# A change to a kernel

A Trainium2 kernel in raw Bass. Each change is traced through the code before it is run; then its result is given, and at the end why.

## The inputs

From the reference program:

~~~python
kernel_name = 'mk_gnn_preln_d2_gnn_r8_8da96c'
~~~

The reference program's inputs, by name, type and shape:

~~~text
x: float32 [1250, 512]
src: int32 [21250]
dst: int32 [21250]
edge_attr_20: float32 [21250, 20]
edge_attr_3: float32 [21250, 3]
edge_weight: float32 [21250]
L0_gnn_W_in2f_s: float32 [128, 128]
L0_gnn_W_in2f_v: float32 [128, 128]
L0_gnn_Wf1: float32 [20, 128]
L0_gnn_bf1: float32 [128]
L0_gnn_Wf2: float32 [128, 768]
L0_gnn_bf2: float32 [768]
L0_gnn_W1_s: float32 [256, 128]
L0_gnn_W1_v: float32 [256, 128]
L0_gnn_W2_s: float32 [128, 128]
L0_gnn_W2_v: float32 [128, 128]
L1_gnn_W1: float32 [128, 512]
L1_gnn_b1: float32 [128]
L1_gnn_W2: float32 [64, 128]
L1_gnn_b2: float32 [64]
L1_gnn_Wd1: float32 [128, 64]
L1_gnn_bd1: float32 [128]
L1_gnn_Wd2: float32 [256, 128]
L1_gnn_bd2: float32 [256]
L1_gnn_Wd3: float32 [512, 256]
L1_gnn_bd3: float32 [512]
~~~

## The kernel

This version passes the check below. Parts that the changes do not touch are left out, as marked.

~~~python
from contextlib import ExitStack
import numpy as np
import concourse.bass as bass
import concourse.mybir as mybir
F32 = mybir.dt.float32
BF16 = mybir.dt.bfloat16
F16 = mybir.dt.float16
I32 = mybir.dt.int32
U32 = mybir.dt.uint32
ALU = mybir.AluOpType
ACT = mybir.ActivationFunctionType
AX_X = mybir.AxisListType.X
P = 128
N = 1250
NB = (N + P - 1) // P
NPAD = NB * P
# ... lines 17 to 19 left out
SW = 64
SB = NPAD // SW
HALF = NPAD // 2
# ... lines 23 to 27 left out
D = 512
C = 128
RBF = 20
RW = 32
CO, SRCL, KEYS, KEYD, DST = 20, 24, 25, 26, 27
# ... lines 33 to 38 left out
BC = 10
BATCHES = EC // BC
assert BATCHES % 2 == 1 and EC % BC == 0
def gnn_kernel(nc, a, out):
    ctx = ExitStack()
    with ctx:
        def sem(name):
            return ctx.enter_context(nc.semaphore(name))
        def keep(name, shape, dt):
            return ctx.enter_context(nc.sbuf_tensor(name, shape, dt))
        rec_dram = nc.dram_tensor("rec_dram", [E + 1, RW], F32).ap()
        node_dram = nc.dram_tensor("node_dram", [NPAD, D], F32).ap()
        AGG = keep("AGG", [P, SB, D], F32)
        AT = keep("AT", [P, SB, HALF], F32)
        X = keep("X", [P, NB, D], F32)
        EIDX = keep("EIDX", [P, NTX], U32)
        FLUSH = keep("FLUSH", [1, NT // UN], I32)
        BLOCK = keep("BLOCK", [1, NT + 1], I32)
        ident = keep("ident", [P, P], F32)
        onesf = keep("onesf", [P, P], F32)
# ... lines 59 to 63 left out
        w1s = keep("w1s", [P, 2, C], F32)
        w1v = keep("w1v", [P, 2, C], F32)
        w2s = keep("w2s", [P, C], F32)
        w2v = keep("w2v", [P, C], F32)
        w1T = keep("w1T", [P, 4, P], F32)
        w2T = keep("w2T", [P, SW], F32)
        wd1T = keep("wd1T", [P, P], F32)
        wd2T = keep("wd2T", [P, 2 * P], F32)
        wd3T = keep("wd3T", [P, 2, D], F32)
        b1c = keep("b1c", [P, 1], F32)
        b2c = keep("b2c", [P, 1], F32)
        bd1c = keep("bd1c", [P, 1], F32)
        bd2c = keep("bd2c", [P, 2], F32)
        bd3r = keep("bd3r", [P, D], F32)
        epsc = keep("epsc", [P, 1], F32)
        halfc = keep("halfc", [P, 1], F32)
# ... lines 80 to 84 left out
def spread(ap, axis, n):
    shape = list(ap.shape)
    shape[axis] = n
    return ap.broadcast_to(shape)
class Chain:
    def __init__(self, engine, semaphore):
        self.engine, self.semaphore, self.count = engine, semaphore, 0
    def link(self, instruction):
        self.count += 1
        instruction.then_inc(self.semaphore, 1)
        self.engine.wait_ge(self.semaphore, self.count)
def prologue(nc, a, k):
    AGG, AT, X, EIDX, FLUSH = k["AGG"], k["AT"], k["X"], k["EIDX"], k["FLUSH"]
    ident, onesf = k["ident"], k["onesf"]
    rec_dram, node_dram = k["rec_dram"], k["node_dram"]
    w2p, bias3, ones3, wf1 = k["w2p"], k["bias3"], k["ones3"], k["wf1"]
    with ExitStack() as ctx:
        def sb(name, shape, dt):
            return ctx.enter_context(nc.sbuf_tensor("sort_" + name, shape, dt))
        def ps(name, shape, dt=F32):
            return ctx.enter_context(nc.psum_tensor("sort_" + name, shape, dt))
        def sem(name):
            return ctx.enter_context(nc.semaphore("sort_" + name))
# ... lines 108 to 156 left out
        stats = sb("stats", [P, NB, 6], F32)
        mv = sb("mv", [P, NB, 2], F32)
        std = sb("std", [P, NB], F32)
        rstd = sb("rstd", [P, NB], F32)
        shift = sb("shift", [P, NB], F32)
        spare = AGG[:, :, :].rearrange("p b d -> p (b d)")[:, SB * EC + EC:]
        H = spare[:, 0:2 * D].rearrange("p (i d) -> p i d", i=2)
        HT = spare[:, 2 * D:4 * D].rearrange("p (i c n) -> p i c n", i=2, c=4)
        GS = spare[:, 4 * D:6 * D].rearrange("p (i d) -> p i d", i=2)
# ... lines 166 to 204 left out
        s_gc = sem("s_gc")
        s_gout = [sem(f"s_gout{i}") for i in range(2)]
# ... lines 207 to 209 left out
        v_chain = sem("v_chain")
        p_chain = sem("p_chain")
        p_zero = sem("p_zero")
        block = ctx.enter_context(nc.Block())
        @block.sync
        def _(sp):
            sp.dma_start(srci[:, :], a["src"].rearrange("(p c) -> p c", p=EP)).then_inc(s_edges, 16)
            sp.dma_start(dsti[:, :], a["dst"].rearrange("(p c) -> p c", p=EP)).then_inc(s_edges, 16)
            sp.dma_start(dirs[:, :, :], a["edge_attr_3"].rearrange("(p c) i -> p c i", p=EP)).then_inc(s_dirs, 16)
            sp.dma_start(rcut[:, :], a["edge_weight"].rearrange("(p c) -> p c", p=EP)).then_inc(s_dirs, 16)
            sp.wait_ge(s_xzero, 1)
            sp.dma_start(X[:, 0:NB - 1, :],
                         a["x"][0:(NB - 1) * P, :].rearrange("(b p) d -> p b d", p=P)).then_inc(s_x, 16)
            sp.dma_start(X[0:LAST, NB - 1, :], a["x"][(NB - 1) * P:N, :]).then_inc(s_x, 16)
            for i, name in enumerate(("W_in2f_s", "W_in2f_v")):
                sp.dma_start(win[:, i, :], a["L0_gnn_" + name]).then_inc(s_raw, 16)
            sp.dma_start(w1raw[:, :], a["L1_gnn_W1"]).then_inc(s_raw, 16)
            sp.dma_start(w2raw[:, :], a["L1_gnn_W2"]).then_inc(s_raw, 16)
            for i in range(2):
                sp.dma_start(wd1raw[:, i, :], a["L1_gnn_Wd1"]).then_inc(s_raw, 16)
            sp.dma_start(wd2raw[:, :, :], a["L1_gnn_Wd2"].rearrange("(j p) n -> p j n", p=P)).then_inc(s_raw, 16)
            sp.dma_start(wd3raw[:, :, :], a["L1_gnn_Wd3"].rearrange("(j p) n -> p j n", p=P)).then_inc(s_raw, 16)
# ... lines 232 to 243 stand in the diff
        @block.scalar
        def _(act):
            act.dma_start(REC[:, :, 0:RBF], a["edge_attr_20"].rearrange("(p c) w -> p c w", p=EP)).then_inc(s_attr, 16)
            n = 0
            act.wait_ge(s_xzero, 2)
            for i in range(GT):
                act.dma_start(wf1[RW * i:RW * i + RBF, i, :], a["L0_gnn_Wf1"]).then_inc(s_weights, 16)
            act.dma_start(k["bf1c"][:, :], a["L0_gnn_bf1"].rearrange("(p o) -> p o", o=1)).then_inc(s_weights, 16)
            for w, name in ((k["w1s"], "W1_s"), (k["w1v"], "W1_v")):
                act.dma_start(w[:, :, :], a["L0_gnn_" + name].rearrange("(f k) c -> f k c", k=2)).then_inc(s_weights, 16)
            for w, name in ((k["w2s"], "W2_s"), (k["w2v"], "W2_v")):
                act.dma_start(w[:, :], a["L0_gnn_" + name]).then_inc(s_weights, 16)
            act.dma_start(k["b1c"][:, :], a["L1_gnn_b1"].rearrange("(p o) -> p o", o=1)).then_inc(s_weights, 16)
            for i in range(2):
                act.dma_start(k["b2c"][SW * i:SW * i + SW, :],
                              a["L1_gnn_b2"].rearrange("(p o) -> p o", o=1)).then_inc(s_weights, 16)
            act.dma_start(k["bd1c"][:, :], a["L1_gnn_bd1"].rearrange("(p o) -> p o", o=1)).then_inc(s_weights, 16)
            for i in range(2):
                act.dma_start(k["bd2c"][:, i:i + 1],
                              a["L1_gnn_bd2"][P * i:P * i + P].rearrange("(p o) -> p o", o=1)).then_inc(s_weights, 16)
            act.dma_start(k["bd3r"][:, :], spread(a["L1_gnn_bd3"].rearrange("(o n) -> o n", o=1), 0, P)).then_inc(s_weights, 16)
            act.wait_ge(s_var, 1)
            act.wait_ge(s_const, 1)
            act.activation(std[:, :], mv[:, :, 1], ACT.Sqrt, bias=k["epsc"][:, 0:1]).then_inc(s_std, 1)
            act.wait_ge(s_norm2, 1)
            act.activation(norm[:, :], gain[:, :], ACT.Sqrt).then_inc(s_norm, 1)
            act.wait_ge(s_ln, 1)
            def normalise(b):
                if b >= 2:
                    act.wait_ge(s_ht, b - 1)
                act.activation(H[:, b % 2, :], X[:, b, :], ACT.Relu, bias=shift[:, b:b + 1],
                               scale=rstd[:, b:b + 1]).then_inc(s_h, 1)
            def turned(b):
                act.wait_ge(s_ht, b + 1)
                if b >= 2:
                    act.wait_ge(s_g, b - 1)
                act.copy(HT[:, b % 2, :, :].rearrange("p c n -> p (c n)"), psT[:, b % 2, :]).then_inc(s_htc, 1)
            normalise(0)
            normalise(1)
            turned(0)
            for b in range(NB):
                if b + 2 < NB:
                    normalise(b + 2)
                if b + 1 < NB:
                    turned(b + 1)
                act.wait_ge(s_g, b + 1)
                if b >= 2:
                    act.wait_ge(s_gout[b % 2], 16 * (b // 2))
                act.mul(GS[:, b % 2, :], psG[:, b % 2, :], float(C) ** -0.5).then_inc(s_gc, 1)
# ... lines 293 to 310 left out
        def _(pool):
            chain = Chain(pool, p_chain)
# ... lines 313 to 345 left out
        def _(dve):
            chain = Chain(dve, v_chain)
# ... lines 348 to 439 left out
            dve.tensor_scalar(k["w1s"][:, 0, :], k["w1s"][:, 0, :], float(2 * C) ** -0.5, None, ALU.mult)
            dve.tensor_scalar(k["w1s"][:, 1, :], k["w1s"][:, 1, :], float(6 * C) ** -0.5, None, ALU.mult)
            dve.tensor_scalar(k["w1v"][:, :, :], k["w1v"][:, :, :], float(2 * C) ** -0.5, None, ALU.mult)
            dve.tensor_scalar(k["w2s"][:, :], k["w2s"][:, :], float(C) ** -0.5, None, ALU.mult)
            link(dve.tensor_scalar(k["w2v"][:, :], k["w2v"][:, :], float(C) ** -0.5, None, ALU.mult))
# ... lines 445 to 470 left out
            def transposes(b):
                pe.wait_ge(s_h, b + 1)
                if b >= 2:
                    pe.wait_ge(s_htc, b - 1)
                h = H[:, b % 2, :]
                hv = h[:, C:D].rearrange("p (c i) -> p i c", i=3)
                pe.transpose(psT[:, b % 2, 0:P], h[:, 0:C], ident[:, :])
                for i in range(3):
                    last = pe.transpose(psT[:, b % 2, P * (i + 1):P * (i + 2)], hv[:, i, :], ident[:, :])
                last.then_inc(s_ht, 1)
# ... lines 481 to 522 left out
def edge_loop(nc, k):
    AGG, AT, EIDX, FLUSH, BLOCK = k["AGG"], k["AT"], k["EIDX"], k["FLUSH"], k["BLOCK"]
    ident, w2p, bias3, ones3, wf1, bf1c = k["ident"], k["w2p"], k["bias3"], k["ones3"], k["wf1"], k["bf1c"]
    halfc, iota64, iotah = k["halfc"], k["iota64"], k["iotah"]
    rec_dram, node_dram = k["rec_dram"], k["node_dram"]
    with ExitStack() as ctx:
        def sb(name, shape, dt):
            return ctx.enter_context(nc.sbuf_tensor("loop_" + name, shape, dt))
        def ps(name, shape, dt=F32):
            return ctx.enter_context(nc.psum_tensor("loop_" + name, shape, dt))
        def sem(name):
            return ctx.enter_context(nc.semaphore("loop_" + name))
# ... lines 535 to 554 left out
        psA = ps("psA", [P, D])
# ... lines 556 to 582 left out
        block = ctx.enter_context(nc.Block())
        @block.gpsimd
        def _(pool):
# ... lines 586 to 602 left out
            with pool.Fori(0, GROUPS // 2) as i:
                for q in range(2):
# ... lines 605 to 615 left out
                    pool.sem_inc(pool_turn, 1)
# ... lines 617 to 621 left out
        def _(act):
            def attributes():
                for j in range(GT):
                    rows = slice(RW * j, RW * j + RBF)
                    last = act.copy(fT[rows, :], psF[rows, 0:P])
                last.then_inc(fT_ready, 1)
            def soften(n):
                act.wait_ge(z_ready, n + 1)
                act.wait_ge(h_ready, n + 1)
                act.activation(absz[:, :], psZ[:, 0:GT * P], ACT.Abs, bias=bf1c[:, 0:1]).then_inc(abs_done, 1)
                act.activation(relz[:, :], psZ[:, 0:GT * P], ACT.Relu, bias=bf1c[:, 0:1]).then_inc(z_used, 1)
                act.wait_ge(abs_done, n + 1)
                act.activation(expz[:, :], absz[:, :], ACT.Exp, scale=-1.0).then_inc(exp_done, 1)
                act.wait_ge(exp_done, n + 1)
                act.activation(logz[:, :], expz[:, :], ACT.Ln, bias=halfc[:, 0:1], scale=0.5).then_inc(soft_done, 1)
            def factors(q, n, tiles):
                act.wait_ge(hot_ready, n + 1)
                for j in tiles:
                    for c in range(4):
                        last = act.activation(shot[:, q, j, c, :], hot[:, q, j, :], ACT.Copy,
                                              scale=rec[:, q, j, CO + c:CO + c + 1])
                if tiles[-1] == GT - 1:
                    last.then_inc(shot_ready, 1)
            def begin_along(q):
                for j in range(GT):
                    last = act.activation(along[:, q, j, :], node[:, q, j, C:2 * C], ACT.Copy,
                                          scale=rec[:, q, j, CO + 1:CO + 2])
                last.then_inc(along_begun, 1)
            def empty(t):
                b = act.value_load(BLOCK[0:1, bass.ds(t, 1)], min_val=0, max_val=SB - 1)
                act.wait_ge(summed, t + 1)
                act.copy(AT[:, bass.ds(b, 1), 0:D].rearrange("p o d -> p (o d)"), psN[:, 0, :])
                act.copy(AT[:, bass.ds(b, 1), D:HALF].rearrange("p o d -> p (o d)"),
                         psN[:, 1, 0:HALF - D]).then_inc(counts_copied, 1)
                act.wait_ge(counts_copied, t + 1)
                act.copy(psN[:, 0, :], zerof[:, :])
                act.copy(psN[:, 1, 0:HALF - D], zerof[:, 0:HALF - D]).then_inc(counts_flushed, 1)
            def flush(t, ended):
                with act.If(ended > 0):
                    empty(t)
                with act.Else():
                    act.wait_ge(summed, t + 1)
                    act.sem_inc(counts_copied, 1)
                    act.sem_inc(counts_flushed, 1)
            act.preload_act_table_set("natural_log_exp_and_others")
            act.wait_ge(zeroed, 3)
# ... lines 668 to 676 stand in the diff
            with act.Fori(0, GROUPS // 2) as i:
                for q in range(2):
                    s = 2 * i + q
                    if q == 0:
                        ends = act.value_load(FLUSH[0:1, bass.ds(i, 1)], min_val=0, max_val=(1 << UN) - 1)
                    flush(UN * i + GT * q, (ends >> (GT * q)) & 1)
                    soften(s + 1)
                    factors(1 - q, s + 1, (0,))
                    flush(UN * i + GT * q + 1, (ends >> (GT * q + 1)) & 1)
                    factors(1 - q, s + 1, (1,))
# ... lines 687 to 691 left out
                    factors(1 - q, s + 1, (2,))
            empty(NT)
        @block.vector
        def _(dve):
            def number(q, n):
                dve.tensor_copy(stage[:, q, :], EIDX[:, bass.ds(GT * n, GT)]).then_inc(staged, 1)
            def hots(q, n):
                dve.tensor_tensor(hot[:, q, :, :], spread(iota64[:, :].rearrange("p (o w) -> p o w", o=1), 1, GT),
                                  spread(rec[:, q, :, SRCL:SRCL + 1], 2, SW), ALU.is_equal).then_inc(hot_ready, 1)
# ... lines 701 to 706 left out
            def hidden(q, n, free=None):
                dve.wait_ge(soft_done, n + 1)
                dve.wait_ge(z_used, n + 1)
                dve.tensor_tensor(h[:, q, :], relz[:, :], logz[:, :], ALU.add).then_inc(h_ready, 1)
            def end_along(q, n):
                dve.wait_ge(along_begun, n + 1)
                for i in (1, 2):
                    for j in range(GT):
                        if i == 2:
                            dve.wait_ge(along_x, GT * n + j + 1)
                        last = dve.scalar_tensor_tensor(out=along[:, q, j, :], in0=node[:, q, j, C * (1 + i):C * (2 + i)],
                                                        scalar=rec[:, q, j, CO + 1 + i:CO + 2 + i],
                                                        in1=along[:, q, j, :], op0=ALU.mult, op1=ALU.add)
# ... lines 720 to 722 left out
            def products(q, j, r):
# ... lines 724 to 726 left out
                xv = node[:, q, j, C:D].rearrange("p (i f) -> p i f", i=3)
                wd = spread(psW[:, r, 3 * C:4 * C].rearrange("p (o f) -> p o f", o=1), 1, 3)
                dve.tensor_tensor(prod[:, r, 3:6, :], wd, xv, ALU.mult).then_inc(prod_done, 1)
# ... lines 730 to 780 left out
        def _(pe):
# ... lines 782 to 797 left out
            def add(dst, left, right):
                return pe.matmul(dst, left, right, start=False, stop=False, skip_group_check=True)
            def sums(q, j, r):
                def to(kind):
                    return psA[:, SW * kind:SW * (kind + 1)]
                add(to(0), prod[:, r, 0, :], shot[:, q, j, 0, :])
                add(psA[:, SW * 2:SW * 5], prod[:, r, 1, :], shot[:, q, j, 1:4, :].rearrange("p c w -> p (c w)"))
                add(to(1), prod[:, r, 2, :], hot[:, q, j, :])
                for i in range(3):
                    add(to(5 + i), prod[:, r, 3 + i, :], shot[:, q, j, 0, :])
            def counts(q, j):
                add(psN[:, 0, :], khot[:, q, j, :], dhot[:, q, j, 0:D])
                add(psN[:, 1, 0:HALF - D], khot[:, q, j, :], dhot[:, q, j, D:HALF]).then_inc(summed, 1)
# ... lines 811 to 820 left out
            with pe.Fori(0, GROUPS // 2) as i:
                for q in range(2):
                    s = 2 * i + q
                    for j in range(GT):
# ... lines 825 to 842 left out
                        sums(q, j, u % 2)
                        pe.wait_ge(counts_flushed, t + 1)
                        counts(q, j)
            pe.wait_ge(flushed, NT + 1)
            pe.wait_ge(counts_flushed, NT + 1)
            open_sums(False, True)
def epilogue(nc, out, k):
    AGG, AT, X, ident, onesf = k["AGG"], k["AT"], k["X"], k["ident"], k["onesf"]
    w1s, w1v, w2s, w2v = k["w1s"], k["w1v"], k["w2s"], k["w2v"]
# ... lines 852 to 1113 stand in the diff
            for b in range(SB):
                hf = b * SW // HALF
# ... lines 1116 to 1166 stand in the diff
        "L1_gnn_W1", "L1_gnn_b1", "L1_gnn_W2", "L1_gnn_b2", "L1_gnn_Wd1", "L1_gnn_bd1",
        "L1_gnn_Wd2", "L1_gnn_bd2", "L1_gnn_Wd3", "L1_gnn_bd3"]
def kernel(**inputs):
    import numpy as _np
    import concourse.bacc as _bacc
    from concourse import mybir as _mybir
    from concourse.bass_utils import run_bass_kernel_spmd as _run
    nc = _bacc.Bacc("TRN2", target_bir_lowering=False, num_devices=1)
    arrays, args = {}, {}
    for name in _INS:
        v = _np.ascontiguousarray(inputs[name])
        arrays[f"in_{name}_dram"] = v
        args[name] = nc.dram_tensor(f"in_{name}_dram", v.shape, _mybir.dt.from_np(v.dtype), kind="ExternalInput").ap()
# ... lines 1180 to 1183 left out
~~~

## The check

Each version is built for the chip and then run in the instruction-level simulator with its race detector on. The run must end, and the outputs must be finite and agree with the reference within bounds. A version can fail by a data race, a semaphore race, a deadlock, NaN or inf, wrong values, a read of memory that it has not written, or a refusal by the build. The simulator fills memory that was never written with NaN and refuses most reads of bytes that still belong to an earlier tile. The race detector takes semaphore waits and drains, with what follows from them, as order. Queue order serves between TensorE's matmuls and transposes, except in the row-tile case below; on another engine it does not order a compute instruction's write after an earlier compute instruction's read, whatever the distance. It also counts as data races, when nothing orders them, two engines on one PSUM bank and 32-partition quadrant, reads included; two matmuls from different row tiles of one tiling mode into one bank and quadrant; and two Pool instructions in which different Q7 cores both read or both write the same 16 partitions, the cores being counted from each operand's start partition. A wait on an engine's compute instruction covers its earlier compute instructions. Most reads of SBUF or PSUM bytes last written under another tensor's name are refused, padding included.

## Change 1, to the kernel above

~~~diff
--- before.py
+++ after.py
@@ -232,12 +232,12 @@
             sp.dma_start(wf2raw[:, :], a["L0_gnn_Wf2"][:, 0:D]).then_inc(s_raw, 16)
             for i in range(3):
                 sp.dma_start(bf2r[i:i + 1, :], a["L0_gnn_bf2"][0:D].rearrange("(o n) -> o n", o=1)).then_inc(s_raw, 16)
+            for b in range(NB):
+                sp.wait_ge(s_gc, b + 1)
+                sp.dma_start(node_dram[b * P:(b + 1) * P, :], GS[:, b % 2, :]).then_inc(s_gout[b % 2], 16)
             sp.wait_ge(s_rec, 1)
             sp.dma_start(rec_dram[1:E + 1, :].rearrange("(p c) w -> p c w", p=EP), REC[:, :, :]).then_inc(s_recs, 16)
             sp.dma_start(rec_dram[0:1, :], rec0[:, :]).then_inc(s_recs, 16)
-            for b in range(NB):
-                sp.wait_ge(s_gc, b + 1)
-                sp.dma_start(node_dram[b * P:(b + 1) * P, :], GS[:, b % 2, :]).then_inc(s_gout[b % 2], 16)
             for i in range(2):
                 sp.wait_ge(s_gout[i], 16 * (NB // 2))
             sp.wait_ge(s_recs, 32)
@@ -668,9 +668,9 @@
             act.wait_ge(rec_turned, 1)
             attributes()
             soften(0)
-            factors(0, 0, (0, 1, 2))
             act.wait_ge(node_in[0], 16 * GT)
             begin_along(0)
+            factors(0, 0, (0, 1, 2))
             act.wait_ge(rec_turned, 2)
             act.wait_ge(z_ready, 1)
             attributes()
@@ -852,262 +852,299 @@
     w1T, w2T, wd1T, wd2T, wd3T = k["w1T"], k["w2T"], k["wd1T"], k["wd2T"], k["wd3T"]
     b1c, b2c, bd1c, bd2c, bd3r, epsc, halfc = (k[n] for n in ("b1c", "b2c", "bd1c", "bd2c", "bd3r", "epsc", "halfc"))
     COLS = [(0, 512), (512, 512), (1024, 256)]
+    OF = [range(0, 4), range(4, 8), range(8, 10)]
     HCOLS = [(0, 512), (512, HALF - 512)]
+    CUT = 384
+    CHUNKS = [range(0, NB // 2), range(NB // 2, NB)]
     with ExitStack() as ctx:
         def sb(name, shape, dt):
             return ctx.enter_context(nc.sbuf_tensor("end_" + name, shape, dt))
-        def ps(name, shape, dt=F32):
-            return ctx.enter_context(nc.psum_tensor("end_" + name, shape, dt))
         def sem(name):
             return ctx.enter_context(nc.semaphore("end_" + name))
         ST = sb("ST", [P, NPAD], F32)
         VT = sb("VT", [P, 3, NPAD], F32)
         absS = sb("absS", [P, NPAD], F32)
         relS = sb("relS", [P, NPAD], F32)
-        stats = sb("stats2", [P, NB, 6], F32)
-        mv = sb("mv2", [P, NB, 2], F32)
-        std = sb("std2", [P, NB], F32)
-        rstd = sb("rstd2", [P, NB], F32)
-        shift = sb("shift2", [P, NB], F32)
-        H = sb("H2", [P, 2, D], F32)
+        stats = sb("stats", [P, NB, 6], F32)
+        mv = sb("mv", [P, NB, 2], F32)
+        std = sb("std", [P, NB], F32)
+        rstd = sb("rstd", [P, NB], F32)
+        shift = sb("shift", [P, NB], F32)
+        H = sb("H", [P, 2, D], F32)
         dsum = sb("dsum", [P, HALF], F32)
         dinv = sb("dinv", [P, NPAD], F32)
         dcol = sb("dcol", [P, NB], F32)
-        N1 = sb("N1", [P, NB, P], F32)
-        N2 = sb("N2", [P, NB, SW], F32)
         YO = sb("YO", [P, 2, D], F32)
+        swap = sb("swap", [P, NB, HALF], F32)
+        A = AT[:, :, :].rearrange("p (n two) c -> p n (two c)", two=2)
         agg = AGG[:, :, :].rearrange("p b d -> p (b d)")
         HT = agg[:, 0:4 * NPAD].rearrange("p (c n) -> p c n", c=4)
-        G1 = agg[:, 4 * NPAD:6 * NPAD].rearrange("p (b f) -> p b f", b=SB)
-        G2 = agg[:, 6 * NPAD:8 * NPAD].rearrange("p (b f) -> p b f", b=SB)
+        N1 = agg[:, 4 * NPAD:5 * NPAD].rearrange("p (b f) -> p b f", b=NB)
+        N2 = agg[:, 5 * NPAD:5 * NPAD + NB * SW].rearrange("p (b f) -> p b f", b=NB)
         vt = VT[:, :, :].rearrange("p i n -> p (i n)")
         Y2T = vt[:, 0:2 * NPAD].rearrange("p (m n) -> p m n", m=2)
         Y1T = vt[:, 2 * NPAD:3 * NPAD]
         H1T = ST[:, :]
-        Z = absS[:, 0:HALF]
+        Z = absS[0:SW, :]
         SC = relS[:, :]
-        psA = [ps(f"psA{i}", [P, D]) for i in range(4)]
-        psB = [ps(f"psB{i}", [P, D]) for i in range(4)]
-        mm1 = sem("mm1")
-        ev1 = sem("ev1")
-        softS = sem("softS")
-        a_chain = sem("a_chain")
-        v_chain = sem("v_chain2")
-        mm2 = sem("mm2")
-        x_new = sem("x_new")
-        var_ok = sem("var_ok")
-        std_ok = sem("std_ok")
-        ln_ok = sem("ln_ok")
+        bank = [ctx.enter_context(nc.psum_tensor(f"end_bank{i}", [P, D], F32)) for i in range(8)]
+        SBANK, VBANK = bank[0:3], bank[3:8]
+        XBANK = bank[4:8]
+        TBANK, GBANK = (bank[1], bank[3]), (bank[0], bank[2])
+        L1BANK, L2BANK = bank[4:7], (bank[1], bank[3], bank[7])
+        Y1BANK, Y2BANK, Y3BANK = bank[4:7], (bank[0], bank[2]), (bank[7], bank[1], bank[3])
+        s_mm, s_in = sem("s_mm"), sem("s_in")
+        exp_ok, ln2_ok = sem("exp_ok"), sem("ln2_ok")
+        v_mm, v_in = sem("v_mm"), sem("v_in")
+        soft = sem("soft")
+        loops = sem("loops")
+        swapped = sem("swapped")
+        restored = sem("restored")
+        sum_dve = sem("sum_dve")
+        sum_pool = sem("sum_pool")
+        pool_chain = sem("pool_chain")
+        v_chain = sem("v_chain")
+        deg_mm = sem("deg_mm")
+        dcol_sqrt, dcol_ok = sem("dcol_sqrt"), sem("dcol_ok")
+        row_sqrt, dinv_ok = sem("row_sqrt"), sem("dinv_ok")
+        x_mm, x_new = sem("x_mm"), sem("x_new")
+        var_ok, std_ok, ln_ok = sem("var_ok"), sem("std_ok"), sem("ln_ok")
         h_ok = sem("h_ok")
-        tr = sem("tr")
-        trc = sem("trc")
-        deg_ok = sem("deg_ok")
-        deg_mm = sem("deg_mm")
-        sqrt_ok = sem("sqrt_ok")
-        dinv_ok = sem("dinv_ok")
-        col_mm = sem("col_mm")
-        col_ok = sem("col_ok")
-        g1m = sem("g1m")
-        g1c = sem("g1c")
-        g1d = sem("g1d")
-        g2d = sem("g2d")
-        l1m = sem("l1m")
-        l1v = sem("l1v")
-        l1c = sem("l1c")
-        g2z = sem("g2z")
-        g2m = sem("g2m")
-        g2c = sem("g2c")
-        l2m = sem("l2m")
-        l2v = sem("l2v")
-        zc = sem("zc")
-        y1m = sem("y1m")
-        y1c = sem("y1c")
-        y2m = sem("y2m")
-        y2c = sem("y2c")
-        y3m = sem("y3m")
-        y3c = sem("y3c")
+        x_bias = sem("x_bias")
+        tr, trc = sem("tr"), sem("trc")
+        g1_mm, g1_in = sem("g1_mm"), sem("g1_in")
+        l1_mm, l1_scaled, l1_in = sem("l1_mm"), sem("l1_scaled"), sem("l1_in")
+        g2_mm, g2_in = sem("g2_mm"), sem("g2_in")
+        l2_mm, l2_scaled, l2_in = sem("l2_mm"), sem("l2_scaled"), sem("l2_in")
+        y1_mm, y1_in = sem("y1_mm"), sem("y1_in")
+        y2_mm, y2_in = sem("y2_mm"), sem("y2_in")
+        y3_mm, y3_in = sem("y3_mm"), sem("y3_in")
         s_out = [sem(f"s_out{i}") for i in range(2)]
         block = ctx.enter_context(nc.Block())
         @block.sync
         def _(sp):
-            sp.wait_ge(g1c, NB)
-            for par in range(2):
-                for hf in range(2):
-                    sp.dma_start(G1[SW * hf:SW * hf + SW, par::2, :], N1[SW * par:SW * par + SW, :, :]).then_inc(g1d, 16)
-            sp.wait_ge(g2z, 1)
-            sp.wait_ge(g2c, NB)
-            for par in range(2):
-                for hf in range(2):
-                    sp.dma_start(G2[SW * hf:SW * hf + SW, par::2, SW * hf:SW * hf + SW],
-                                 N2[SW * par:SW * par + SW, :, :]).then_inc(g2d, 16)
+            sp.wait_ge(loops, 1)
+            sp.dma_start(swap[0:SW, :, :], AT[SW:P, 0::2, :]).then_inc(swapped, 16)
+            sp.dma_start(swap[SW:P, :, :], AT[0:SW, 1::2, :]).then_inc(swapped, 16)
             for b in range(NB):
-                sp.wait_ge(y3c, b + 1)
+                sp.wait_ge(y3_in, b + 1)
                 rows = P if b < NB - 1 else LAST
                 sp.dma_start(out[b * P:b * P + rows, :], YO[0:rows, b % 2, :]).then_inc(s_out[b % 2], 16)
             for i in range(2):
                 sp.wait_ge(s_out[i], 16 * (NB // 2))
         @block.gpsimd
         def _(pool):
-            pool.wait_ge(mm1, 12)
-            pool.memset(G2, 0.0).then_inc(g2z, 1)
+            chain = Chain(pool, pool_chain)
+            pool.wait_ge(loops, 1)
+            chain.link(pool.tensor_tensor(dsum[:, CUT:HALF], AT[:, 0, CUT:HALF], AT[:, 1, CUT:HALF], ALU.add))
+            for b in range(2, SB):
+                chain.link(pool.tensor_tensor(dsum[:, CUT:HALF], dsum[:, CUT:HALF], AT[:, b, CUT:HALF], ALU.add))
+            pool.sem_inc(sum_pool, 1)
+            pool.wait_ge(sum_dve, 1)
+            pool.wait_ge(swapped, 32)
+            pool.tensor_copy(AT[0:SW, 1::2, :], swap[0:SW, :, :]).then_inc(restored, 1)
+            pool.tensor_copy(AT[SW:P, 0::2, :], swap[SW:P, :, :]).then_inc(restored, 1)
         @block.tensor
         def _(pe):
             def sums(kind, c0, n):
                 return AGG[:, c0 // SW:(c0 + n) // SW, SW * kind:SW * (kind + 1)]
+            for m, (c0, w) in enumerate(COLS):
+                pe.matmul(SBANK[m][:, 0:w], w1s[:, 0, :], sums(0, c0, w), start=True, stop=False)
+                pe.matmul(SBANK[m][:, 0:w], w1s[:, 1, :], sums(1, c0, w), start=False, stop=True).then_inc(s_mm, 1)
             n = 0
             for c0, w in COLS:
-                for o in range(4):
-                    if n >= 4:
-                        pe.wait_ge(ev1, n - 3)
-                    left = w1s if o == 0 else w1v
-                    even, odd = (0, 1) if o == 0 else (1 + o, 4 + o)
-                    pe.matmul(psA[n % 4][:, 0:w], left[:, 0, :], sums(even, c0, w), start=True, stop=False)
-                    pe.matmul(psA[n % 4][:, 0:w], left[:, 1, :], sums(odd, c0, w), start=False, stop=True).then_inc(mm1, 1)
+                for i in range(3):
+                    if n >= 5:
+                        pe.wait_ge(v_in, n - 4)
+                    v = VBANK[n % 5]
+                    pe.matmul(v[:, 0:w], w1v[:, 0, :], sums(2 + i, c0, w), start=True, stop=False)
+                    pe.matmul(v[:, 0:w], w1v[:, 1, :], sums(5 + i, c0, w), start=False, stop=True).then_inc(v_mm, 1)
                     n += 1
-            pe.wait_ge(ev1, 12)
-            pe.wait_ge(deg_ok, 1)
-            for hf in range(2):
-                for m, (c0, w) in enumerate(HCOLS):
-                    last = pe.matmul(psA[2 * hf + m][:, 0:w], onesf[SW * hf:SW * hf + SW, :],
-                                     dsum[SW * hf:SW * hf + SW, c0:c0 + w], start=True, stop=True)
-            last.then_inc(deg_mm, 1)
-            pe.wait_ge(ev1, 12)
-            pe.wait_ge(softS, 1)
+            pe.wait_ge(v_in, 9)
+            pe.wait_ge(soft, 1)
             for b in range(NB):
-                if b >= 2:
-                    pe.wait_ge(x_new, b - 1)
-                bank = psB[b % 2]
-                cols = slice(b * P, (b + 1) * P)
-                pe.matmul(bank[:, 0:C], ST[:, cols], w2s[:, :], start=True, stop=True)
+                if b == 4:
+                    pe.wait_ge(sum_dve, 1)
+                    pe.wait_ge(sum_pool, 1)
+                    pe.wait_ge(s_in, 3)
+                    for d in range(NB):
+                        hf = d * P // HALF
+                        rows, c0 = slice(SW * hf, SW * hf + SW), d * P - HALF * hf
+                        pe.matmul(bank[0][:, d:d + 1], dsum[rows, c0:c0 + P], onesf[rows, 0:1], start=True, stop=True)
+                    for hf in range(2):
+                        rows = slice(SW * hf, SW * hf + SW)
+                        pe.matmul(bank[1 + 2 * hf][:, 0:D], onesf[rows, :], dsum[rows, 0:D], start=True, stop=True)
+                        last = pe.matmul(bank[2][:, P * hf:P * hf + HALF - D], onesf[rows, :], dsum[rows, D:HALF],
+                                         start=True, stop=True)
+                    last.then_inc(deg_mm, 1)
+                if b >= 4:
+                    pe.wait_ge(x_new, b - 3)
+                x, cols = XBANK[b % 4], slice(b * P, (b + 1) * P)
+                pe.matmul(x[:, 0:C], ST[:, cols], w2s[:, :], start=True, stop=True)
                 for i in range(3):
-                    last = pe.matmul(bank[:, C * (i + 1):C * (i + 2)], VT[:, i, cols], w2v[:, :], start=True, stop=True)
-                last.then_inc(mm2, 1)
-            pe.wait_ge(dinv_ok, 1)
-            for b in range(NB):
-                last = pe.matmul(psA[0][:, b:b + 1], dinv[0:1, b * P:(b + 1) * P], onesf[0:1, 0:1], start=True, stop=True)
-            last.then_inc(col_mm, 1)
-            for b in range(NB):
+                    last = pe.matmul(x[:, C * (i + 1):C * (i + 2)], VT[:, i, cols], w2v[:, :], start=True, stop=True)
+                last.then_inc(x_mm, 1)
+            def transposes(b):
                 pe.wait_ge(h_ok, b + 1)
                 if b >= 2:
                     pe.wait_ge(trc, b - 1)
                 for c in range(4):
-                    last = pe.transpose(psB[2 + b % 2][:, P * c:P * (c + 1)], H[:, b % 2, P * c:P * (c + 1)], ident[:, :])
+                    last = pe.transpose(TBANK[b % 2][:, P * c:P * (c + 1)], H[:, b % 2, P * c:P * (c + 1)], ident[:, :])
                 last.then_inc(tr, 1)
-            pe.wait_ge(trc, NB)
-            pe.wait_ge(col_ok, 1)
+            pe.wait_ge(dcol_sqrt, 1)
+            pe.wait_ge(row_sqrt, 1)
+            transposes(0)
             for b in range(NB):
+                if b + 1 < NB:
+                    transposes(b + 1)
+                pe.wait_ge(trc, b + 1)
                 if b >= 2:
-                    pe.wait_ge(g1c, b - 1)
+                    pe.wait_ge(g1_in, b - 1)
                 for c in range(4):
-                    last = pe.matmul(psB[b % 2][:, 0:P], HT[:, c, b * P:(b + 1) * P], w1T[:, c, :],
+                    last = pe.matmul(GBANK[b % 2][:, 0:P], HT[:, c, b * P:(b + 1) * P], w1T[:, c, :],
                                      start=(c == 0), stop=(c == 3))
-                last.then_inc(g1m, 1)
-            pe.wait_ge(g1d, 64)
-            for b in range(SB):
-                for hf in range(2):
-                    rows = slice(SW * hf, SW * hf + SW)
-                    for m, (c0, w) in enumerate(HCOLS):
-                        last = pe.matmul(psA[2 * hf + m][:, 0:w], G1[rows, b, :], AT[rows, b, c0:c0 + w],
-                                         start=(b == 0), stop=(b == SB - 1))
-            last.then_inc(l1m, 1)
-            pe.wait_ge(l1c, 4)
-            for b in range(NB):
-                if b >= 2:
-                    pe.wait_ge(g2c, b - 1)
-                pe.matmul(psB[b % 2][:, 0:SW], H1T[:, b * P:(b + 1) * P], w2T[:, :], start=True, stop=True).then_inc(g2m, 1)
-            pe.wait_ge(g2d, 64)
-            for b in range(SB):
-                for m, (c0, w) in enumerate(HCOLS):
-                    last = pe.matmul(psA[m][:, 0:w], G2[:, b, :], AT[:, b, c0:c0 + w], start=(b == 0), stop=(b == SB - 1))
-            last.then_inc(l2m, 1)
-            pe.wait_ge(zc, 1)
-            for hf in range(2):
-                rows = slice(SW * hf, SW * hf + SW)
-                for m, (c0, w) in enumerate(HCOLS):
-                    pe.matmul(psB[2 * hf + m][:, 0:w], wd1T[rows, :], Z[rows, c0:c0 + w], start=True,
-                              stop=True).then_inc(y1m, 1)
-            pe.wait_ge(y1c, 4)
+                last.then_inc(g1_mm, 1)
+            def neighbours(banks, left, rows, m, done):
+                c0, w = COLS[m]
+                for b in range(NB):
+                    last = pe.matmul(banks[m][0:rows, 0:w], left[:, b, :], A[:, b, c0:c0 + w],
+                                     start=(b == 0), stop=(b == NB - 1))
+                last.then_inc(done, 1)
+            def second(m):
+                pe.wait_ge(l1_in, m + 1)
+                for b in OF[m]:
+                    if b >= 2:
+                        pe.wait_ge(g2_in, b - 1)
+                    pe.matmul(GBANK[b % 2][:, 0:SW], H1T[:, b * P:(b + 1) * P], w2T[:, :], start=True,
+                              stop=True).then_inc(g2_mm, 1)
+            pe.wait_ge(g1_in, NB)
+            pe.wait_ge(x_new, NB)
+            pe.wait_ge(restored, 2)
+            neighbours(L1BANK, N1, P, 0, l1_mm)
+            neighbours(L1BANK, N1, P, 1, l1_mm)
+            second(0)
+            neighbours(L1BANK, N1, P, 2, l1_mm)
+            second(1)
+            second(2)
+            def decode1(m):
+                c0, w = COLS[m]
+                pe.wait_ge(l2_in, m + 1)
+                pe.matmul(Y1BANK[m][:, 0:w], wd1T[0:SW, :], Z[:, c0:c0 + w], start=True, stop=True).then_inc(y1_mm, 1)
+            def decode2(m):
+                c0, w = COLS[m]
+                pe.wait_ge(y1_in, m + 1)
+                for n in range(2):
+                    if m:
+                        pe.wait_ge(y2_in, 2 * m + n - 1)
+                    pe.matmul(Y2BANK[n][:, 0:w], wd2T[:, P * n:P * n + P], Y1T[:, c0:c0 + w], start=True,
+                              stop=True).then_inc(y2_mm, 1)
+            def decode3(m):
+                pe.wait_ge(y2_in, 2 * m + 2)
+                for b in OF[m]:
+                    if b >= 3:
+                        pe.wait_ge(y3_in, b - 2)
+                    y, cols = Y3BANK[b % 3], slice(b * P, (b + 1) * P)
+                    pe.matmul(y[:, :], Y2T[:, 0, cols], wd3T[:, 0, :], start=True, stop=False)
+                    pe.matmul(y[:, :], Y2T[:, 1, cols], wd3T[:, 1, :], start=False, stop=True).then_inc(y3_mm, 1)
+            pe.wait_ge(g2_in, NB)
+            neighbours(L2BANK, N2, SW, 0, l2_mm)
+            neighbours(L2BANK, N2, SW, 1, l2_mm)
+            decode1(0)
+            decode2(0)
+            neighbours(L2BANK, N2, SW, 2, l2_mm)
+            decode1(1)
+            decode2(1)
+            pe.wait_ge(l2_scaled, 3)
+            decode3(0)
+            decode1(2)
+            decode2(2)
+            decode3(1)
+            decode3(2)
+        @block.scalar
+        def _(act):
+            act.preload_act_table_set("natural_log_exp_and_others")
+            for m, (c0, w) in enumerate(COLS):
+                act.wait_ge(s_mm, m + 1)
+                act.activation(absS[:, c0:c0 + w], SBANK[m][:, 0:w], ACT.Abs)
+                act.activation(relS[:, c0:c0 + w], SBANK[m][:, 0:w], ACT.Relu).then_inc(s_in, 1)
+            act.wait_ge(s_in, 3)
+            act.activation(absS[:, :], absS[:, :], ACT.Exp, scale=-1.0).then_inc(exp_ok, 1)
+            act.wait_ge(exp_ok, 1)
+            act.activation(absS[:, :], absS[:, :], ACT.Ln, bias=halfc[:, 0:1], scale=0.5).then_inc(ln2_ok, 1)
             n = 0
             for c0, w in COLS:
-                for m in range(2):
-                    if n >= 4:
-                        pe.wait_ge(y2c, n - 3)
-                    pe.matmul(psA[n % 4][:, 0:w], wd2T[:, P * m:P * m + P], Y1T[:, c0:c0 + w], start=True,
-                              stop=True).then_inc(y2m, 1)
+                for i in range(3):
+                    act.wait_ge(v_mm, n + 1)
+                    act.copy(VT[:, i, c0:c0 + w], VBANK[n % 5][:, 0:w]).then_inc(v_in, 1)
                     n += 1
-            pe.wait_ge(y2c, 6)
-            for b in range(NB):
-                if b >= 4:
-                    pe.wait_ge(y3c, b - 3)
-                cols = slice(b * P, (b + 1) * P)
-                pe.matmul(psB[b % 4][:, :], Y2T[:, 0, cols], wd3T[:, 0, :], start=True, stop=False)
-                pe.matmul(psB[b % 4][:, :], Y2T[:, 1, cols], wd3T[:, 1, :], start=False, stop=True).then_inc(y3m, 1)
-        @block.scalar
-        def _(act):
-            chain = Chain(act, a_chain)
-            n = 0
-            for c0, w in COLS:
-                for o in range(4):
-                    act.wait_ge(mm1, n + 1)
-                    dst = relS[:, c0:c0 + w] if o == 0 else VT[:, o - 1, c0:c0 + w]
-                    act.copy(dst, psA[n % 4][:, 0:w]).then_inc(ev1, 1)
-                    n += 1
-            act.preload_act_table_set("natural_log_exp_and_others")
-            act.wait_ge(ev1, 12)
-            chain.link(act.activation(absS[:, :], relS[:, :], ACT.Abs))
-            chain.link(act.activation(absS[:, :], absS[:, :], ACT.Exp, scale=-1.0))
-            chain.link(act.activation(absS[:, :], absS[:, :], ACT.Ln, bias=halfc[:, 0:1], scale=0.5))
-            act.activation(relS[:, :], relS[:, :], ACT.Relu).then_inc(ev1, 1)
             act.wait_ge(deg_mm, 1)
+            act.activation(dcol[:, :], bank[0][:, 0:NB], ACT.Sqrt).then_inc(dcol_sqrt, 1)
             for hf in range(2):
-                for m, (c0, w) in enumerate(HCOLS):
-                    act.activation(dinv[:, HALF * hf + c0:HALF * hf + c0 + w], psA[2 * hf + m][:, 0:w],
-                                   ACT.Sqrt).then_inc(sqrt_ok, 1)
-            act.wait_ge(var_ok, 1)
-            act.activation(std[:, :], mv[:, :, 1], ACT.Sqrt, bias=epsc[:, 0:1]).then_inc(std_ok, 1)
-            act.wait_ge(ln_ok, 1)
+                at = HALF * hf
+                act.activation(dinv[:, at:at + D], bank[1 + 2 * hf][:, :], ACT.Sqrt)
+                last = act.activation(dinv[:, at + D:at + HALF], bank[2][:, P * hf:P * hf + HALF - D], ACT.Sqrt)
+            last.then_inc(row_sqrt, 1)
+            def deviations(m):
+                blocks = slice(CHUNKS[m][0], CHUNKS[m][-1] + 1)
+                act.wait_ge(var_ok, m + 1)
+                act.activation(std[:, blocks], mv[:, blocks, 1], ACT.Sqrt, bias=epsc[:, 0:1]).then_inc(std_ok, 1)
+                act.wait_ge(ln_ok, m + 1)
             def normalise(b):
+                if b == CHUNKS[1][0]:
+                    deviations(1)
                 if b >= 2:
                     act.wait_ge(tr, b - 1)
                 act.activation(H[:, b % 2, :], X[:, b, :], ACT.Relu, bias=shift[:, b:b + 1],
                                scale=rstd[:, b:b + 1]).then_inc(h_ok, 1)
-            normalise(0)
-            for b in range(NB):
-                if b + 1 < NB:
-                    normalise(b + 1)
+            def turned(b):
                 act.wait_ge(tr, b + 1)
                 act.copy(HT[:, :, b * P:(b + 1) * P],
-                         psB[2 + b % 2][:, :].rearrange("p (c n) -> p c n", c=4)).then_inc(trc, 1)
-            act.wait_ge(col_ok, 1)
+                         TBANK[b % 2][:, :].rearrange("p (c n) -> p c n", c=4)).then_inc(trc, 1)
+            deviations(0)
+            normalise(0)
+            normalise(1)
+            turned(0)
             for b in range(NB):
-                act.wait_ge(g1m, b + 1)
-                act.activation(N1[:, b, :], psB[b % 2][:, 0:P], ACT.Copy, scale=dcol[:, b:b + 1]).then_inc(g1c, 1)
-            n = 0
-            for hf in range(2):
-                for c0, w in HCOLS:
-                    act.wait_ge(l1v, n + 1)
-                    at = HALF * hf + c0
-                    act.activation(H1T[:, at:at + w], SC[:, at:at + w], ACT.Relu, bias=b1c[:, 0:1]).then_inc(l1c, 1)
-                    n += 1
-            for b in range(NB):
-                act.wait_ge(g2m, b + 1)
-                act.activation(N2[:, b, :], psB[b % 2][:, 0:SW], ACT.Copy, scale=dcol[:, b:b + 1]).then_inc(g2c, 1)
-            act.wait_ge(l2v, 1)
-            act.activation(Z, SC[:, 0:HALF], ACT.Identity, bias=b2c[:, 0:1]).then_inc(zc, 1)
-            n = 0
-            for hf in range(2):
-                for m, (c0, w) in enumerate(HCOLS):
-                    act.wait_ge(y1m, n + 1)
-                    at = HALF * hf + c0
-                    act.activation(Y1T[:, at:at + w], psB[2 * hf + m][:, 0:w], ACT.Relu, bias=bd1c[:, 0:1]).then_inc(y1c, 1)
-                    n += 1
-            n = 0
-            for c0, w in COLS:
-                for m in range(2):
-                    act.wait_ge(y2m, n + 1)
-                    act.activation(Y2T[:, m, c0:c0 + w], psA[n % 4][:, 0:w], ACT.Relu,
-                                   bias=bd2c[:, m:m + 1]).then_inc(y2c, 1)
-                    n += 1
+                if b + 2 < NB:
+                    normalise(b + 2)
+                if b + 1 < NB:
+                    turned(b + 1)
+                if b == 0:
+                    act.wait_ge(dcol_ok, 1)
+                act.wait_ge(g1_mm, b + 1)
+                act.activation(N1[:, b, :], GBANK[b % 2][:, 0:P], ACT.Copy, scale=dcol[:, b:b + 1]).then_inc(g1_in, 1)
+            def first_out(m):
+                c0, w = COLS[m]
+                act.wait_ge(l1_scaled, m + 1)
+                act.activation(H1T[:, c0:c0 + w], SC[:, c0:c0 + w], ACT.Relu, bias=b1c[:, 0:1]).then_inc(l1_in, 1)
+            def second_in(m):
+                for b in OF[m]:
+                    act.wait_ge(g2_mm, b + 1)
+                    act.activation(N2[:, b, :], GBANK[b % 2][:, 0:SW], ACT.Copy, scale=dcol[:, b:b + 1]).then_inc(g2_in, 1)
+            first_out(0)
+            first_out(1)
+            second_in(0)
+            first_out(2)
+            second_in(1)
+            second_in(2)
+            def second_out(m):
+                c0, w = COLS[m]
+                act.wait_ge(l2_scaled, m + 1)
+                act.activation(Z[:, c0:c0 + w], SC[0:SW, c0:c0 + w], ACT.Identity, bias=b2c[0:SW, 0:1]).then_inc(l2_in, 1)
+            def decoded(m):
+                c0, w = COLS[m]
+                act.wait_ge(y1_mm, m + 1)
+                act.activation(Y1T[:, c0:c0 + w], Y1BANK[m][:, 0:w], ACT.Relu, bias=bd1c[:, 0:1]).then_inc(y1_in, 1)
+                for n in range(2):
+                    act.wait_ge(y2_mm, 2 * m + n + 1)
+                    act.activation(Y2T[:, n, c0:c0 + w], Y2BANK[n][:, 0:w], ACT.Relu,
+                                   bias=bd2c[:, n:n + 1]).then_inc(y2_in, 1)
+            second_out(0)
+            second_out(1)
+            decoded(0)
+            second_out(2)
+            decoded(1)
+            decoded(2)
         @block.vector
         def _(dve):
             chain = Chain(dve, v_chain)
@@ -1116,51 +1153,62 @@
                 rows = slice(SW * hf, SW * hf + SW)
                 col = b * SW - HALF * hf
                 last = dve.tensor_tensor(AT[rows, b, col:col + SW], AT[rows, b, col:col + SW], ident[rows, rows], ALU.add)
+            last.then_inc(loops, 1)
+            dve.wait_ge(loops, 1)
+            dve.tensor_reduce(dsum[:, 0:CUT], AT[:, :, 0:CUT].rearrange("p b n -> p n b"), AX_X, ALU.add).then_inc(sum_dve, 1)
+            dve.wait_ge(ln2_ok, 1)
+            dve.tensor_tensor(ST[:, :], relS[:, :], absS[:, :], ALU.add).then_inc(soft, 1)
+            def update(b):
+                x = XBANK[b % 4]
+                dve.wait_ge(x_mm, b + 1)
+                dve.tensor_tensor(X[:, b, 0:C], x[:, 0:C], X[:, b, 0:C], ALU.add)
+                xv = X[:, b, C:D].rearrange("p (d i) -> p i d", i=3)
+                dve.tensor_tensor(xv, x[:, C:D].rearrange("p (i d) -> p i d", i=3), xv, ALU.add).then_inc(x_new, 1)
+                dve.wait_ge(x_new, b + 1)
+                return dve.bn_stats(stats[:, b, :], X[:, b, :])
+            def variances(m):
+                for b in CHUNKS[m]:
+                    last = dve.bn_aggr(mv[:, b, :], stats[:, b, :])
+                last.then_inc(var_ok, 1)
+            def scales(m):
+                blocks = slice(CHUNKS[m][0], CHUNKS[m][-1] + 1)
+                dve.wait_ge(std_ok, m + 1)
+                chain.link(dve.reciprocal(rstd[:, blocks], std[:, blocks]))
+                dve.scalar_tensor_tensor(out=shift[:, blocks], in0=mv[:, blocks, 0], scalar=-1.0, in1=rstd[:, blocks],
+                                         op0=ALU.mult, op1=ALU.mult).then_inc(ln_ok, 1)
+            for b in CHUNKS[0]:
+                last = update(b)
             chain.link(last)
-            dve.tensor_reduce(dsum[:, :], AT[:, :, :].rearrange("p b n -> p n b"), AX_X, ALU.add).then_inc(deg_ok, 1)
-            dve.wait_ge(ev1, 13)
-            dve.tensor_tensor(ST[:, :], relS[:, :], absS[:, :], ALU.add).then_inc(softS, 1)
-            dve.wait_ge(sqrt_ok, 4)
+            variances(0)
+            for b in CHUNKS[1]:
+                last = update(b)
+                if b == CHUNKS[1][1]:
+                    scales(0)
+                    dve.wait_ge(dcol_sqrt, 1)
+                    dve.reciprocal(dcol[:, :], dcol[:, :]).then_inc(dcol_ok, 1)
+            chain.link(last)
+            variances(1)
+            scales(1)
+            dve.wait_ge(row_sqrt, 1)
             dve.reciprocal(dinv[:, :], dinv[:, :]).then_inc(dinv_ok, 1)
+            dve.wait_ge(h_ok, NB)
+            dve.tensor_tensor(X[:, :, :], X[:, :, :], spread(bd3r[:, :].rearrange("p (o d) -> p o d", o=1), 1, NB),
+                              ALU.add).then_inc(x_bias, 1)
+            dve.wait_ge(dinv_ok, 1)
+            for m, (c0, w) in enumerate(COLS):
+                dve.wait_ge(l1_mm, m + 1)
+                dve.tensor_tensor(SC[:, c0:c0 + w], L1BANK[m][:, 0:w], dinv[:, c0:c0 + w], ALU.mult).then_inc(l1_scaled, 1)
+            for m, (c0, w) in enumerate(COLS):
+                dve.wait_ge(l2_mm, m + 1)
+                dve.wait_ge(l1_in, m + 1)
+                dve.tensor_tensor(SC[0:SW, c0:c0 + w], L2BANK[m][0:SW, 0:w], dinv[0:SW, c0:c0 + w],
+                                  ALU.mult).then_inc(l2_scaled, 1)
+            dve.wait_ge(x_bias, 1)
             for b in range(NB):
-                dve.wait_ge(mm2, b + 1)
-                dve.tensor_tensor(X[:, b, 0:C], psB[b % 2][:, 0:C], X[:, b, 0:C], ALU.add)
-                xv = X[:, b, C:D].rearrange("p (d i) -> p i d", i=3)
-                dve.tensor_tensor(xv, psB[b % 2][:, C:D].rearrange("p (i d) -> p i d", i=3), xv, ALU.add).then_inc(x_new, 1)
-                dve.wait_ge(x_new, b + 1)
-                last = dve.bn_stats(stats[:, b, :], X[:, b, :])
-            chain.link(last)
-            for b in range(NB):
-                last = dve.bn_aggr(mv[:, b, :], stats[:, b, :])
-            last.then_inc(var_ok, 1)
-            dve.wait_ge(std_ok, 1)
-            chain.link(dve.reciprocal(rstd[:, :], std[:, :]))
-            dve.scalar_tensor_tensor(out=shift[:, :], in0=mv[:, :, 0], scalar=-1.0, in1=rstd[:, :],
-                                     op0=ALU.mult, op1=ALU.mult).then_inc(ln_ok, 1)
-            dve.wait_ge(col_mm, 1)
-            dve.tensor_copy(dcol[:, :], psA[0][:, 0:NB]).then_inc(col_ok, 1)
-            dve.wait_ge(h_ok, NB)
-            chain.link(dve.tensor_tensor(X[:, :, :], X[:, :, :],
-                                         spread(bd3r[:, :].rearrange("p (o d) -> p o d", o=1), 1, NB), ALU.add))
-            dve.wait_ge(l1m, 1)
-            for hf in range(2):
-                for m, (c0, w) in enumerate(HCOLS):
-                    at = HALF * hf + c0
-                    dve.tensor_tensor(SC[:, at:at + w], psA[2 * hf + m][:, 0:w], dinv[:, at:at + w],
-                                      ALU.mult).then_inc(l1v, 1)
-            dve.wait_ge(l2m, 1)
-            dve.wait_ge(l1c, 4)
-            for hf in range(2):
-                rows = slice(SW * hf, SW * hf + SW)
-                for m, (c0, w) in enumerate(HCOLS):
-                    at = HALF * hf + c0
-                    last = dve.tensor_tensor(SC[rows, c0:c0 + w], psA[m][rows, 0:w], dinv[rows, at:at + w], ALU.mult)
-            last.then_inc(l2v, 1)
-            for b in range(NB):
-                dve.wait_ge(y3m, b + 1)
+                dve.wait_ge(y3_mm, b + 1)
                 if b >= 2:
                     dve.wait_ge(s_out[b % 2], 16 * (b // 2))
-                dve.tensor_tensor(YO[:, b % 2, :], psB[b % 4][:, :], X[:, b, :], ALU.add).then_inc(y3c, 1)
+                dve.tensor_tensor(YO[:, b % 2, :], Y3BANK[b % 3][:, :], X[:, b, :], ALU.add).then_inc(y3_in, 1)
 _INS = ["x", "src", "dst", "edge_attr_20", "edge_attr_3", "edge_weight",
         "L0_gnn_W_in2f_s", "L0_gnn_W_in2f_v", "L0_gnn_Wf1", "L0_gnn_bf1", "L0_gnn_Wf2", "L0_gnn_bf2",
         "L0_gnn_W1_s", "L0_gnn_W1_v", "L0_gnn_W2_s", "L0_gnn_W2_v",
~~~

### Trace

1. The diff, hunk by hunk.
   - Sync queue, prologue: the ten `node_dram` stores now precede `wait_ge(s_rec, 1)` and the `rec_dram` stores. This touches GS, REC, `s_gc`, `s_gout` and `s_recs`.
   - Scalar queue, edge loop: `factors(0, 0, (0, 1, 2))` moves behind `begin_along(0)`. This touches `rec`, `node`, `along`, `shot` and `hot_ready`.
   - Epilogue, declarations: `swap` [128, 10, 640] is new, N1 and N2 move into AGG, `A` is a view of AT, eight PSUM banks get named groups, and most of the semaphores are new.
   - Epilogue, sync and pool: AT halves are exchanged through `swap`, and Pool adds columns 384..639 of `dsum`.
   - Epilogue, tensor: S, V, x, degrees, transposes, layers and decoder are reissued over the banks.
   - Epilogue, scalar and vector: matching evacuations, with the variances and deviations in two chunks of five blocks.

2. Sync order. The question is whether `s_gc` can depend on the record stores now behind it. Printed lines give `s_gc` from `act.mul`, which waits `s_g` and `s_gout[b % 2]` at `16 * (b // 2)`. For b = 2 that is 16, from store 0, which is ahead in the queue. For b = 9 it is 64, from stores 1, 3, 5 and 7. The chain back goes through `s_htc`, `s_h` and `s_ln`, and the only printed line that waits on `s_recs` is the last of the sync queue, behind all these stores. Some DVE and Pool lines are left out, so nothing printed closes a cycle.

3. `begin_along(0)` reads `rec[:, 0, ...]` before the `hot_ready` wait. Was that wait its only order after the record load? Ahead of it stand `act.wait_ge(rec_turned, 1)` and `act.wait_ge(node_in[0], 16 * GT)`. By its name `rec_turned` marks a turn of the records of group 0 into `psF`; the increment itself is left out. No printed line opens a gap here.

4. SBUF space. New `swap` is 10 * 640 * 4 = 25600 bytes, while N1 (5120) and N2 (2560) leave, so the growth is 17920 bytes. The printed kept tensors, from AGG 40960, AT 51200 and X 20480 through the weights, come near 127 KB. The epilogue's come near 73 KB. Lines 59 to 63 and 80 to 84 are left out, as is `NTX`, so the total cannot be formed.

5. The swap. Does `A` hold the right blocks? `A[p, n, 0:640]` is `AT[p, 2n]` and `A[p, n, 640:1280]` is `AT[p, 2n+1]`. AT row 64*hf + r of block b holds source r of block b and columns of half hf. For n = 0, rows 0..63 need block 0 with half 1, which lay in `AT[64:128, 0]`. `swap[0:SW]` takes `AT[SW:P, 0::2]` and Pool copies it to `AT[0:SW, 1::2]`, which is right. Rows 64..127 need block 1, half 0, and the second copy gives it. n = 9 goes likewise with blocks 18 and 19.

6. Order around the swap. Pool overwrites AT after `sum_dve`, `swapped` 32 and its own linked adds, so all AT readers are done. The two copies touch partitions 0..63 and 64..127, on both sides, so no two Q7 cores meet on one group of 16. The linked adds each wait for the last. PE waits `restored` 2, which needs both copies.

7. S and V. S uses banks 0 to 2 and V uses banks 3 to 7. At n = 5, PE waits `v_in` 1, the copy of n = 0 out of bank 3; at n = 8 it waits 4. ACT does S, Exp and Ln first, with waits `s_in` 3 and `exp_ok` 1 between in-place steps, then copies V. No circular wait. `soft` follows `ln2_ok`, which covers `relS` and `absS`.

8. x banks. b = 0..3 use banks 4 to 7, entered after `v_in` 9. b = 4 waits `x_new` 1 and b = 9 waits 6, each for the update that read the same bank. These are K = 128 matmuls, so queue order serves within PE.

9. The degree matmuls at b = 4. PE waits `sum_dve`, `sum_pool` and `s_in` 3, so `dsum` and banks 0 to 2 are ready. Bank 3 is free by `v_in` 9. Then
   `rows, c0 = slice(SW * hf, SW * hf + SW), d * P - HALF * hf`
   `pe.matmul(bank[0][:, d:d + 1], dsum[rows, c0:c0 + P], onesf[rows, 0:1], start=True, stop=True)`.
   - d = 0..4: hf = 0, rows 0..63, c0 = 0..512.
   - d = 5..9: hf = 1, rows 64..127, c0 = 0..512.
   
   The operands start at partition 0 and then at 64, with K = 64, so these are two row tiles of one tiling mode. All ten outputs cover 128 partitions of `bank[0]`, in different columns.

10. Does anything order d = 4 before d = 5? No wait or increment stands in the loop; only the last matmul of the whole group carries `deg_mm`. The TensorE page of the Trainium skill says small-K matmuls on different row groups run concurrently. The PSUM page says different row tiles may not access one bank at the same time, that software must synchronise them, and that disjoint columns still collide. The check excepts row tiles from queue order. So d = 4 and d = 5 stand unordered in bank 0, in all four quadrants.

11. The same happens again in `bank[2][:, P * hf:P * hf + HALF - D]`: hf = 0 writes columns 0..127 from rows 0..63, and hf = 1 writes columns 128..255 from rows 64..127, with no wait between. Banks 1 and 3 take one row tile each. The removed code kept the halves apart with `psA[2 * hf + m]`, four banks for four products.

12. Remaining places, briefly. Transposes enter banks 1 and 3 after `row_sqrt`, and GBANK 0 and 2 are covered by `dcol_sqrt` and `row_sqrt`. `dcol` is inverted before `dcol_ok`, which ACT waits at b = 0. `scales(0)` waits `std_ok` 1, which ACT gives after `deg_mm`, and PE issues that after `x_new` 0 needs only, so no cycle. `neighbours` uses K = 128, and `decode1` only rows 0..63, into banks 4 to 6.

13. Weighing. The row-tile conflict in bank 0, and again in bank 2, does not depend on scheduling: no semaphore separates the pairs. Numbers would come out well formed in program order. A space refusal is possible but cannot be shown. The forecast is a data race, reported at the degree matmuls.

Verdict before the run: it fails with a data race (chance of passing: 7 in 100).

### Result

The version failed with a data race.

~~~text
PsumBankConflict: PSUM bank conflict (core 0): PE WRITE(end_bank0) and the earlier PE WRITE(end_bank0) both use PSUM bank 0, partitions 0-31, and nothing orders them: the earlier instruction is PE instruction #2606 and engine PE is only synchronized with PE instructions through #2585. PSUM collision: two Tensor Engine matmuls from different row tiles (stationary operands at SBUF partitions 0 and 64, tiling mode 64x128) write the same PSUM bank quadrant (partitions 0-127 and 0-127) without ordering. The PE array runs different row tiles of one tiling mode concurrently; on trn2 this is NRT error 1004 (PSUM_COLLISION) at 4 or more fp32 columns per matmul and silently wrong sums at 1-2 columns.
Prior Instruction I-2008 :  PE Matmult out=[dt.float32@end_bank0_set+4:[[512, 128], [1, 1]]] in=[dt.float32@onesf_set:[[128, 64], [1, 1]], dt.float32@end_dsum_set+512:[[640, 64], [1, 128]]] start_tensor_calc=True stop_tensor_calc=True tile_size=(64, 128) tile_position=(0, 0) 
Current Instruction I-2009 :  PE Matmult out=[dt.float32@end_bank0_set+5:[[512, 128], [1, 1]]] in=[dt.float32@onesf_set+8192:[[128, 64], [1, 1]], dt.float32@end_dsum_set+40960:[[640, 64], [1, 128]]] start_tensor_calc=True stop_tensor_calc=True tile_size=(64, 128) tile_position=(64, 0) 
~~~

## Trying a fix

Steps 9 and 10 found it: I-2008 and I-2009 are d = 4 and d = 5, columns 4 and 5 of end_bank0, tile positions (0, 0) and (64, 0). Step 11's pair in bank[2] needs mending too. Banks 4 to 7 hold x, so each half needs its own pair among banks 0 to 3.

~~~diff
--- before.py
+++ after.py
@@ -971,9 +971,9 @@
                         hf = d * P // HALF
                         rows, c0 = slice(SW * hf, SW * hf + SW), d * P - HALF * hf
-                        pe.matmul(bank[0][:, d:d + 1], dsum[rows, c0:c0 + P], onesf[rows, 0:1], start=True, stop=True)
+                        pe.matmul(bank[2 * hf][:, d:d + 1], dsum[rows, c0:c0 + P], onesf[rows, 0:1], start=True, stop=True)
                     for hf in range(2):
                         rows = slice(SW * hf, SW * hf + SW)
                         pe.matmul(bank[1 + 2 * hf][:, 0:D], onesf[rows, :], dsum[rows, 0:D], start=True, stop=True)
-                        last = pe.matmul(bank[2][:, P * hf:P * hf + HALF - D], onesf[rows, :], dsum[rows, D:HALF],
+                        last = pe.matmul(bank[2 * hf][:, P:P + HALF - D], onesf[rows, :], dsum[rows, D:HALF],
                                          start=True, stop=True)
                     last.then_inc(deg_mm, 1)
@@ -1079,9 +1079,12 @@
                     n += 1
             act.wait_ge(deg_mm, 1)
-            act.activation(dcol[:, :], bank[0][:, 0:NB], ACT.Sqrt).then_inc(dcol_sqrt, 1)
+            for hf in range(2):
+                cols = slice(NB // 2 * hf, NB // 2 * (hf + 1))
+                last = act.activation(dcol[:, cols], bank[2 * hf][:, cols], ACT.Sqrt)
+            last.then_inc(dcol_sqrt, 1)
             for hf in range(2):
                 at = HALF * hf
                 act.activation(dinv[:, at:at + D], bank[1 + 2 * hf][:, :], ACT.Sqrt)
-                last = act.activation(dinv[:, at + D:at + HALF], bank[2][:, P * hf:P * hf + HALF - D], ACT.Sqrt)
+                last = act.activation(dinv[:, at + D:at + HALF], bank[2 * hf][:, P:P + HALF - D], ACT.Sqrt)
             last.then_inc(row_sqrt, 1)
             def deviations(m):
~~~

Half 0 now writes only banks 0 and 1, half 1 only banks 2 and 3, so no bank meets both row tiles. Degree columns 0 to 9 and the remainder at 128 to 255 stay disjoint. Every product starts fresh, and deg_mm still ends the group. dcol_sqrt rises once, after both reads, and row_sqrt still guards reuse. No space is added. The remaining risk is a later fault in the long epilogue that this stop hid. Chance of passing: 86 in 100.

The patched version passed the check.

The pass confirms that the conflict reported in bank 0 is gone and that none stands in bank 2, which the message did not name; the patched version was not run on a chip. It cures the fault, adds no wait and gives up none of the change: the scalar queue only fills `dcol` in two pieces, one from each bank. "each half needs its own pair" is too strong, since a wait between the halves could also order them. The bank 2 edit was not tested alone.

## Why change 1 failed

The deciding rule is on the PSUM page of the Trainium skill: different row tiles must not write one bank and quadrant at once, even in disjoint columns, and software has to order them. Before the change the column degrees came from `dinv[0:1, ...]`, one row tile, after `dinv_ok`.

A chip would be harmed: that page measures error 1004 at 4 or more columns and silently wrong sums at 1–2. The degree matmuls write one column each, the tails in `bank[2]` 128.

The trace in hindsight. Steps 10 and 11 decided it and hold; the patched version gives each half its own bank at both places.

Loosely worded, step 12: "`scales(0)` waits `std_ok` 1, which ACT gives after `deg_mm`, and PE issues that after `x_new` 0 needs only". The degree group stands at b == 4, before the first `x_new` wait, so `x_new` 0 is right, but "only" leaves out `v_in` 9, `soft`, `sum_dve`, `sum_pool` and `s_in` 3; its conclusion of no cycle holds.

Steps 2 and 3 rested on left-out lines, and step 4 left the space total open; the failing build reached simulation and the patched version passed, which settles all three for the simulator.

To carry over. When a change gathers matmuls from different row tiles of one tiling mode, such as K = 64 matmuls from both partition halves, into one PSUM bank and quadrant, check that each row tile has its own bank or that a wait or an explicit drain stands between them; disjoint columns do not help.
